# Transformer decoder block with capped causal attention, cross attention and rounded-weight FFN

A Trainium2 kernel in raw Bass, and a series of changes to it. Each change is traced through the code, then its result is given.

The kernel runs four groups of four batch items through causal self-attention with tanh-capped scores, cross attention and a gated feed-forward network. The tensor engine writes eight PSUM banks, and every use of a bank is numbered by `take` and guarded by its `filled` and `drained` semaphores. In parallel, 36 slabs of feed-forward weights pass through the six buffers of `q_w`: SP loads them, DVE prepares, Pool rounds, the scalar engine flags and SP stores them. The tables PREPARED, ROUNDED and FLAGGED state how many slabs each step handles in each turn (group, head group). Each engine runs its own instruction list, and semaphore counts alone order work across engines.

## The inputs

The reference program's inputs, by name, type and shape:

~~~text
x: float32 [16, 128, 512]
ctx_2048: float32 [16, 128, 512]
mask_BxS2_bk0: bool [16, 128]
L0_attn_Wq: float32 [512, 512]
L0_attn_bq: float32 [512]
L0_attn_Wk: float32 [512, 512]
L0_attn_bk: float32 [512]
L0_attn_Wv: float32 [512, 512]
L0_attn_bv: float32 [512]
L0_attn_Wo: float32 [512, 512]
L0_attn_bo: float32 [512]
L0_attn_alibi_slopes: float32 [16]
L0_ffn_gate_w: float32 [512, 1536]
L0_ffn_up_w: float32 [512, 1536]
L0_ffn_down_w: float32 [1536, 512]
L0_ffn_gate_scale: float32 [1536]
L0_ffn_up_scale: float32 [1536]
L0_ffn_down_scale: float32 [512]
~~~

## The kernel

This version passes the check below. Parts that the changes do not touch are left out, as marked.

~~~python
from contextlib import ExitStack
import concourse.bass as bass
from concourse import mybir
B, S, D, H, F = 16, 128, 512, 16, 1536
HD = D // H
P = 128
KT = D // P
GT = 4
G = B // GT
TG = GT * S
HG = H // 4
FT = F // P
EPS = 1e-5
CAP = 30.0
X_SCALE = float(D) ** -0.5
NEG = 1e30
UNBOUNDED = 3e38
EXPONENT_BITS = 0x7F800000
MIN_NORMAL = 2.0 ** -6
ROUNDER = 1.5 * 2.0 ** 20
OVERFLOWS = 2.0 ** 128 / 464.0
ALU = mybir.AluOpType
ACT = mybir.ActivationFunctionType
AX = mybir.AxisListType
F32 = mybir.dt.float32
F32R = mybir.dt.float32r
U32 = mybir.dt.uint32
I32 = mybir.dt.int32
U8 = mybir.dt.uint8
Q_BANK, K_BANK, S_BANK, C_BANK, E_BANK = 0, 1, 2, 6, 7
T2_BANK, RO_BANK, XS_BANK, PT_BANK = 2, 3, 4, 5
F_BANK = 5
Q_BUFS = 6
SLABS = 3 * FT
GU_SLABS = 2 * FT
PLACES = (4, 5, 10, 11, 0, 1, 6, 7, 2, 3, 8, 9)
DOWN_FIRST = 8
ROUNDED = ((4, 1, 1, 2), (4, 4, 0, 2), (3, 3, 0, 2), (2, 3, 0, 2))
FLAGGED = ((2, 1, 1, 2), (3, 5, 0, 2), (3, 3, 0, 2), (2, 4, 0, 2))
PREPARED = ((4, 2, 1, 2), (4, 4, 0, 2), (3, 3, 0, 2), (2, 3, 0, 2))
FIRST, REST, ALL = slice(0, P), slice(P, D), slice(0, D)
W_PARTS = ((0, FIRST), (1, FIRST), (0, REST), (1, REST), (2, ALL), (3, ALL))
V_PART, WO_PART = 4, 5
def slabs_at(table, g, hg):
    first = sum(map(sum, table[:g])) + sum(table[g][:hg])
    return range(first, first + table[g][hg])
def slabs_after(table):
    return range(sum(map(sum, table)), SLABS)
def build(nc, x, memT, mem, mask, wT, small, bo, gate_w, up_w, down_w, down_s, out):
    quantized = nc.dram_tensor("quantized", [SLABS, P, 512], F32).ap()
    with ExitStack() as ctx:
        def sb(name, shape, dt, where=ctx):
            return where.enter_context(nc.sbuf_tensor(name, shape, dt))
        def sem(name):
            return ctx.enter_context(nc.semaphore(name))
        bank = [ctx.enter_context(nc.psum_tensor(f"bank{n}", [P, 512], F32)) for n in range(8)]
        x_res = sb("x_res", [P, B, D], F32)
        xn2 = sb("xn2", [P, GT, D], F32)
        identity = sb("identity", [P, P], F32)
        bn = [sb(f"bn{n}", [P, GT, 6], F32) for n in range(2)]
        mv = [sb(f"mv{n}", [P, GT, 2], F32) for n in range(2)]
        var_eps = [sb(f"var_eps{n}", [P, GT], F32) for n in range(2)]
        rstd = [sb(f"rstd{n}", [P, GT], F32) for n in range(2)]
        minus_half = sb("minus_half", [P, GT], F32)
        shift = sb("shift", [P, GT], F32)
        small_c = sb("small_c", [P, 4 * HG + 2 * FT], F32)
        bq_c, bk_c, bv_c, slope_p = (small_c[:, n * HG:(n + 1) * HG] for n in range(4))
        gate_c, up_c = (small_c[:, 4 * HG + n * FT:4 * HG + (n + 1) * FT] for n in range(2))
        half_gate = sb("half_gate", [P, FT], F32)
        fuse_c = sb("fuse_c", [P, FT], F32)
        ones = sb("ones", [P, P], F32)
        sums_to = sb("sums_to", [P, GT, HD], F32)
        rec = sb("rec", [P, S], F32)
        flags = sb("flags", [P, GU_SLABS], F32)
        flag = sb("flag", [P, 1], F32)
        valid = sb("valid", [P, GT], F32)
        x_bias = sb("x_bias", [P, 2], F32)
        x_den = sb("x_den", [P, 2], F32)
# ... lines 79 to 91 left out
        R_WO, R_XT, R_CT, R_END = 12288, 16384, 20480, 24576
# ... lines 93 to 143 left out
        slope_step, bias_made = sem("slope_step"), sem("bias_made")
        w_hi_made, w_lo_made = sem("w_hi_made"), sem("w_lo_made")
        fuse_c_made = sem("fuse_c_made")
        bn_done, var_ready, eps_added, rstd_ready, xn_ready = (
            [sem(f"{name}{n}") for n in range(2)]
            for name in ("bn_done", "var_ready", "eps_added", "rstd_ready", "xn_ready"))
        filled = [sem(f"filled{n}") for n in range(8)]
        drained = [sem(f"drained{n}") for n in range(8)]
        xT_hi_ready = sem("xT_hi_ready")
        exped, masked = sem("exped"), sem("masked")
        spread, ctx_hi, ctx_lo = sem("spread"), sem("ctx_hi"), sem("ctx_lo")
        bo_added = sem("bo_added")
        shift_step, shift_made, bv_step = sem("shift_step"), sem("shift_made"), sem("bv_step")
        memT_loaded = [sem(f"memT_loaded{n}") for n in range(GT)]
        mem_loaded = [sem(f"mem_loaded{n}") for n in range(GT)]
        mask_step, mask_ready = sem("mask_step"), sem("mask_ready")
        xs_ready, xs_exped, xs_weight = sem("xs_ready"), sem("xs_exped"), sem("xs_weight")
        q_loaded = [sem(f"q_loaded{n}") for n in range(Q_BUFS)]
        q_stored = [sem(f"q_stored{n}") for n in range(Q_BUFS)]
        q_step, q_prepared, q_sum, q_rounded = sem("q_step"), sem("q_prepared"), sem("q_sum"), sem("q_rounded")
        q_over, q_flag, q_flagged, flag_summed = sem("q_over"), sem("q_flag"), sem("q_flagged"), sem("flag_summed")
        gu_loaded = [sem(f"gu_loaded{n}") for n in range(FT)]
        down_loaded, down_late_loaded, down_c_loaded = sem("down_loaded"), sem("down_late_loaded"), sem("down_c_loaded")
        x3_hi_ready, tanh_ready, f_hi_ready, f_lo_ready = (
            sem("x3_hi_ready"), sem("tanh_ready"), sem("f_hi_ready"), sem("f_lo_ready"))
# ... lines 169 to 172 left out
        def wait_filled(e, item):
            b, n = seat[item]
            e.wait_ge(filled[b], n + 1)
            return bank[b]
        def wait_drained(e, item):
            b, n = seat[item]
            e.wait_ge(drained[b], n + 1)
        def drain_sem(item):
            return drained[seat[item][0]]
        def token_tile(g, i):
            return x_res[:, g * GT + i, :]
# ... lines 184 to 188 left out
        def stored(n):
            return q_stored[n % Q_BUFS], 16 * (n // Q_BUFS + 1)
        def lane_two(g):
            return G - 1 + g
        block = ctx.enter_context(nc.Block())
        @block.tensor
        def _(pe):
            def take(item, b):
                seat[item] = (b, seated[b])
                if seated[b]:
                    pe.wait_ge(drained[b], seated[b])
                seated[b] += 1
                return bank[b], filled[b]
            def transposes(dst, src):
                for k in range(KT):
                    ins = pe.transpose(dst[:, k * S:(k + 1) * S], src[:, k * P:(k + 1) * P], identity[:])
                return ins
            def products(dst, pairs):
                for n, (stationary, moving) in enumerate(pairs):
                    ins = pe.matmul(dst, stationary, moving, start=(n == 0), stop=(n == len(pairs) - 1))
                return ins
            def turn_x(g, i, b):
                dst, done = take(("N", g, i), b)
                pe.wait_ge(xn_ready[0], g * GT + i + 1)
                transposes(dst, xn1[:, i, :]).then_inc(done, 1)
            def v_proj(g, i, b):
                wait_drained(pe, ("N", g, i))
                if g == 0:
                    pe.wait_ge(w_lo_made, V_PART + 1)
                dst, done = take(("V", g, i), b)
                t = slice(i * S, (i + 1) * S)
                products(dst[:], [p for k in range(KT) for p in (
                    (xT_hi[:, k, t], w_hi[:, 2, k]), (xT_hi[:, k, t], w_lo[:, 2, k]),
                    (xT_lo[:, k, t], w_hi[:, 2, k]))]).then_inc(done, 1)
            def wo_proj(g, i, b):
                pe.wait_ge(ctx_lo, (g + 1) * HG)
                if g == 0:
                    pe.wait_ge(w_lo_made, WO_PART + 1)
                dst, done = take(("WO", g, i), b)
                t = slice(i * S, (i + 1) * S)
                products(dst[:], [p for k in range(KT) for p in (
                    (cT_hi[:, k, t], wo_hi[:, k]), (cT_hi[:, k, t], wo_lo[:, k]),
                    (cT_lo[:, k, t], wo_hi[:, k]))]).then_inc(done, 1)
            def qk_proj(name, g, hg):
                m = "QK".index(name)
# ... lines 234 to 274 left out
            def context(g, hg):
# ... lines 276 to 281 left out
                for i in range(GT):
# ... lines 283 to 295 left out
                    if i == GT - 1:
                        ins.then_inc(done, 1)
            def cross(g, k, readout=RO_BANK):
                if 0 <= k - 3 < GT:
                    i = k - 3
                    dst, done = take(("RO", g, i), readout)
                    wait_drained(pe, ("PT", g, i))
                    pe.wait_ge(mem_loaded[i], 16 * (g + 1))
                    pe.matmul(dst[:], x_pT[:, i % 2, :], mem_sb[:, i, :], start=True, stop=True).then_inc(done, 1)
                if 0 <= k - 2 < GT:
                    i = k - 2
                    dst, done = take(("PT", g, i), PT_BANK)
                    pe.wait_ge(xs_exped, g * GT + i + 1)
                    pe.transpose(dst[:, 0:S], x_sc[:, i % 2, :], identity[:]).then_inc(done, 1)
                if 0 <= k - 1 < GT:
                    i = k - 1
                    dst, done = take(("XS", g, i), XS_BANK)
                    wait_drained(pe, ("T2", g, i))
                    pe.wait_ge(memT_loaded[i], 16 * (g + 1))
                    products(dst[:, 0:S], [(x2T[:, k_, :], memT_sb[:, i, k_, :]) for k_ in range(KT)]).then_inc(done, 1)
                if k < GT:
                    dst, done = take(("T2", g, k), T2_BANK)
                    pe.wait_ge(xn_ready[1], g * GT + k + 1)
                    transposes(dst, xn2[:, k, :]).then_inc(done, 1)
            def gate_up(g, f, banks):
                if f == 0:
                    for i in range(GT):
                        wait_drained(pe, ("N", G, i) if g == 0 else ("T3", g, i))
                if g == 0:
                    pe.wait_ge(gu_loaded[f], 16)
                for w, name in ((0, "G"), (1, "U")):
                    dst, done = take((name, g, f), banks[w])
                    products(dst[:], [(gu_w[:, PLACES[f], w, k], part[:, k]) for k in range(KT) for part in x3[g]])\
                        .then_inc(done, 1)
            def turn_x3(g, i, b):
                dst, done = take(("T3", g, i), b)
                pe.wait_ge(xn_ready[1], lane_two(g) * GT + i + 1)
                transposes(dst, xn2[:, i, :]).then_inc(done, 1)
            def down(g, i, b, first=0, last=FT):
                if first == 0:
                    take(("D", g, i), b)
                dst, done = bank[b], filled[b]
                t = slice(i * S, (i + 1) * S)
                for f in range(first, last):
                    if i == 0:
                        pe.wait_ge(f_lo_ready, g * FT + f + 1)
                    if g == 0 and i == 0 and f in (0, DOWN_FIRST):
                        pe.wait_ge(down_loaded if f == 0 else down_late_loaded, 16)
                    for n, part in enumerate((f_hi, f_lo)):
                        ins = pe.matmul(dst[:], part[:, f, t], down_q[:, f], start=(f + n == 0), stop=(f + n == FT))
                if last == FT:
                    ins.then_inc(done, 1)
            def bias_through():
                dst, done = take(("BO",), PT_BANK)
                pe.wait_ge(bv_step, KT)
                pe.matmul(dst[:], ones[:], ctxT[:], start=True, stop=True).then_inc(done, 1)
            def flag_sum():
                dst, done = take(("F",), F_BANK)
                pe.wait_ge(flag_summed, 1)
                pe.matmul(dst[:, 0:1], ones[:], flag[:], start=True, stop=True).then_inc(done, 1)
            pe.wait_ge(identity_made, 1)
            for i in range(GT):
                turn_x(0, i, S_BANK + i)
            first_qk("Q")
            first_qk("K")
            for g in range(G):
                scores(g, 0)
                qk_proj("Q", g, 1)
                if g >= 2:
                    cross(g - 2, 2)
                qk_proj("K", g, 1)
                if g >= 2:
                    cross(g - 2, 3)
                for i in range(GT):
                    v_proj(g, i, (C_BANK, E_BANK, Q_BANK, K_BANK)[i])
                    if g == 0 and i == 0:
                        bias_through()
                    if g >= 2 and i != 2:
                        cross(g - 2, (4, 5, None, 6)[i], RO_BANK if i < 3 else Q_BANK)
                context(g, 0)
                scores(g, 1)
                qk_proj("Q", g, 2)
                qk_proj("K", g, 2)
                if g:
                    for i in range(GT):
                        wo_proj(g - 1, i, (C_BANK, E_BANK, Q_BANK, K_BANK)[i])
                context(g, 1)
                scores(g, 2)
# ... lines 384 to 433 left out
        def _(sp):
            x_t = x.rearrange("b s d -> s b d")
            def weights(n):
                m, cols = W_PARTS[n]
                sp.dma_start(raw[m].rearrange("p (k n) -> p k n", k=KT)[:, :, cols],
                             wT[m].rearrange("(k p) n -> p k n", p=P)[:, :, cols]).then_inc(raw_loaded[n], 16)
            for i in range(GT):
                sp.dma_start(x_res[:, i, :], x_t[:, i, :]).then_inc(x_first_loaded[i], 16)
# ... lines 442 to 449 left out
            sp.dma_start(mask_u8[:].rearrange("p b s -> p (b s)"), mask.partition_broadcast(P)).then_inc(mask_loaded, 16)
            def load_slab(n):
                if n >= SLABS:
                    return
                dst = q_w[:, n % Q_BUFS, :]
                if n >= Q_BUFS:
                    sp.wait_ge(*stored(n - Q_BUFS))
                    sp.wait_ge(q_over, n - Q_BUFS + 1)
                if n < GU_SLABS:
                    src = (gate_w, up_w)[n % 2].rearrange("(k p) (f m) -> f p k m", p=P, m=P)[n // 2]
                    sp.dma_start(dst.rearrange("p (k m) -> p k m", k=KT), src).then_inc(q_loaded[n % Q_BUFS], 16)
                else:
                    src = down_w.rearrange("(f p) n -> f p n", p=P)[n - GU_SLABS]
                    sp.dma_start(dst, src).then_inc(q_loaded[n % Q_BUFS], 16)
            def store_slab(n):
                wait_rounded(sp, n)
                sp.dma_start(quantized[n], q_w[:, n % Q_BUFS, :]).then_inc(q_stored[n % Q_BUFS], 16)
            def load_memT(g, i):
                if g:
                    wait_filled(sp, ("XS", g - 1, i))
                else:
                    sp.wait_ge(w_lo_made, WO_PART + 1)
                sp.dma_start(memT_sb[:, i], memT[g * GT + i].rearrange("(k p) m -> p k m", p=P)).then_inc(memT_loaded[i], 16)
            def load_mem(g, i):
                if g:
                    wait_filled(sp, ("RO", g - 1, i))
                sp.dma_start(mem_sb[:, i, :], mem[g * GT + i]).then_inc(mem_loaded[i], 16)
            def load_gate_up(f):
                for n in (2 * f, 2 * f + 1):
                    sp.wait_ge(*stored(n))
                sp.dma_start(gu_w[:, PLACES[f]].rearrange("p w k n -> p w (k n)").bitcast(F32),
                             quantized[2 * f:2 * f + 2].rearrange("w p n -> p w n")).then_inc(gu_loaded[f], 16)
            for n in range(Q_BUFS):
                load_slab(n)
            for m in range(G - 1):
                sp.wait_ge(w_lo_made, m + 3)
                sp.dma_start(x_res[:, GT * (m + 1):GT * (m + 2), :], x_t[:, GT * (m + 1):GT * (m + 2), :])\
                    .then_inc(x_group_loaded[m + 1], 16)
            def slab_steps(slabs):
                for n in slabs:
                    store_slab(n)
                    load_slab(n + Q_BUFS)
            for g in range(G):
                for hg in range(HG):
                    slabs = slabs_at(ROUNDED, g, hg)
                    if hg == 0 and g == G - 1:
                        slab_steps(slabs[:2])
                        slabs = slabs[2:]
                        wait_filled(sp, ("V", g, GT - 1))
                        for f in range(4):
                            load_gate_up(f)
# ... lines 501 to 531 left out
        def _(pool):
            pool.memset(identity[:], 0.0).then_inc(consts_made, 1)
            pool.memset(ones[:], 1.0).then_inc(consts_made, 1)
            pool.memset(minus_half[:], -0.5).then_inc(consts_made, 1)
            pool.memset(sums_to[:], 0.0).then_inc(consts_made, 1)
            pool.iota(part_i[:], pattern=[[0, 1]], base=0, channel_multiplier=1).then_inc(part_made, 1)
            pool.iota(place_n[:], pattern=[[1, S]], base=0, channel_multiplier=0,
                      allow_small_or_imprecise_dtypes=True).then_inc(place_made, 1)
            pool.wait_ge(consts_made, 4)
            pool.affine_select(out=identity[:], in_=identity[:], compare_op=ALU.not_equal, fill=1.0,
# ... lines 542 to 551 left out
            def low_part(g, hg):
                m = g * HG + hg
                pool.wait_ge(ctx_hi, m + 1)
                pool.tensor_tensor(cT_lo[:, hg, :], ctxT[:], cT_hi[:, hg, :].bitcast(F32), ALU.subtract)\
                    .then_inc(ctx_lo, 1)
            def causal(g, hg):
                for j in range(4):
                    pool.wait_ge(exped, (g * HG + hg) * 4 + j + 1)
                    pool.affine_select(out=probs[:, j], in_=probs[:, j], compare_op=ALU.is_ge, fill=0.0,
                                       base=0, pattern=[[0, GT], [1, S]], channel_multiplier=-1).then_inc(masked, 1)
            def round_slabs(slabs):
                for n in slabs:
                    w, m = q_w[:, n % Q_BUFS, :], q_m[:, n % 2, :]
                    pool.wait_ge(q_prepared, n + 1)
                    pool.tensor_tensor(w, w, m, ALU.add).then_inc(q_sum, 1)
                    pool.wait_ge(q_sum, n + 1)
                    pool.tensor_tensor(w, w, m, ALU.subtract).then_inc(q_rounded, 1)
            def flag_slabs(slabs):
                for n in slabs:
                    if n >= GU_SLABS:
                        w = q_w[:, n % Q_BUFS, :]
                        pool.wait_ge(q_flag, n + 1)
                        pool.tensor_tensor(w, w, q_j[:, n % 2, :], ALU.add).then_inc(q_flagged, 1)
            def add_bo(g, i):
                pool.wait_ge(xn_ready[0], (g + 1) * GT)
                if g == 0:
                    wait_drained(pool, ("BO",))
                pool.tensor_tensor(token_tile(g, i), token_tile(g, i), bo_b[:], ALU.add).then_inc(bo_added, 1)
            pool.wait_ge(bits_cast, 1)
            pool.tensor_scalar(even[:], odd[:], -1.0, 1.0, ALU.mult, ALU.add).then_inc(slope_step, 1)
            pool.tensor_scalar(minus_odd[:], odd[:, 0:1], -1.0, 1.0, ALU.mult, ALU.mult).then_inc(slope_step, 1)
            for i in range(GT):
                pool.wait_ge(eps_added[0], i + 1)
                pool.tensor_tensor(rstd[0][:, i:i + 1], var_eps[0][:, i:i + 1], minus_half[:, i:i + 1], ALU.pow)\
                    .then_inc(first_rstd, 1)
            pool.wait_ge(small_loaded, 16)
            pool.tensor_scalar(slope_hi[:], slope_p[:], 1.0, 1.0, ALU.mult, ALU.mult).then_inc(slope_step, 1)
            pool.wait_ge(slope_step, 3)
            pool.tensor_tensor(slope_lo[:], slope_p[:], slope_hi[:].bitcast(F32), ALU.subtract).then_inc(slope_step, 1)
            pool.tensor_scalar(slope_part[:], slope_hi[:].bitcast(F32), even[:, 1:2], 1.0, ALU.mult, ALU.mult)\
                .then_inc(slope_step, 1)
            pool.wait_ge(slope_step, 5)
            pool.tensor_scalar(slope_lo[:], slope_lo[:], odd[:, 1:2], 1.0, ALU.mult, ALU.mult).then_inc(slope_step, 1)
            pool.wait_ge(slope_step, 6)
            pool.tensor_tensor(slope_part[:], slope_part[:], slope_lo[:], ALU.add).then_inc(slope_step, 1)
            pool.wait_ge(slope_step, 7)
            pool.tensor_scalar(in_left[:], slope_part[:], odd[:, 0:1], 1.0, ALU.mult, ALU.mult).then_inc(slope_step, 1)
            pool.tensor_scalar(in_right[:], slope_part[:], even[:, 0:1], 1.0, ALU.mult, ALU.mult).then_inc(slope_step, 1)
            for g in range(G):
                slabs = slabs_at(ROUNDED, g, 0)
                if g:
                    round_slabs(slabs[:1])
                causal(g, 0)
                if g:
                    low_part(g - 1, 3)
                    norm_scale(0, g + 1)
                    for i in range(2):
                        add_bo(g, i)
                    round_slabs(slabs[1:])
                else:
                    round_slabs(slabs)
                flag_slabs(slabs_at(FLAGGED, g, 0))
                slabs = slabs_at(ROUNDED, g, 1)
                if g:
                    round_slabs(slabs[:1])
                else:
                    norm_scale(0, g + 1)
                causal(g, 1)
                if g == 0:
                    low_part(g, 0)
                for i in range(2, GT) if g else range(2):
                    add_bo(g, i)
                round_slabs(slabs[1:] if g else slabs)
                flag_slabs(slabs_at(FLAGGED, g, 1))
                if g:
                    low_part(g, 0)
                if g:
                    norm_scale(1, g - 1)
                slabs = slabs_at(ROUNDED, g, 2)
                if g:
                    round_slabs(slabs[:1])
                causal(g, 2)
                low_part(g, 1)
                if g == 0:
                    add_bo(g, 2)
                round_slabs(slabs[1:] if g else slabs)
                flag_slabs(slabs_at(FLAGGED, g, 2))
                slabs = slabs_at(ROUNDED, g, 3)
                if g:
                    round_slabs(slabs[:1])
                causal(g, 3)
                low_part(g, 2)
                round_slabs(slabs[1:] if g else slabs)
                if g == 0:
                    add_bo(g, 3)
                flag_slabs(slabs_at(FLAGGED, g, 3))
            def ffn_low(g, f):
                pool.wait_ge(f_hi_ready, g * FT + f + 1)
                pool.tensor_tensor(f_lo[:, f, :], fused[:, f % 2, :], f_hi[:, f, :].bitcast(F32),
                                   ALU.subtract).then_inc(f_lo_ready, 1)
            late, flagged = slabs_after(ROUNDED), slabs_after(FLAGGED)
            ffn_low(0, 0)
            low_part(G - 1, 3)
            ffn_low(0, 1)
            round_slabs(late[:1])
            for f in range(2, FT):
                ffn_low(0, f)
# ... lines 659 to 670 left out
        def _(act):
            def weight_high(n):
                m, cols = W_PARTS[n]
                act.wait_ge(raw_loaded[n], 16)
                dst = w_hi[:, m] if m < 3 else wo_hi
                act.activation(dst[:, :, cols], raw[m].rearrange("p (k n) -> p k n", k=KT)[:, :, cols],
                               ACT.Copy).then_inc(w_hi_made, 1)
            def x_high(g, i):
                src = wait_filled(act, ("N", g, i))
                act.activation(xT_hi[:, :, i * S:(i + 1) * S], src[:].rearrange("p (k s) -> p k s", k=KT),
                               ACT.Copy).then_inc(xT_hi_ready, 1)
            def k_out(g, hg):
                src = wait_filled(act, ("K", g, hg))
                act.activation(kT[:], src[:], ACT.Identity, bias=bk_c[:, hg:hg + 1]).then_inc(drain_sem(("K", g, hg)), 1)
            def q_out(g, hg):
                src = wait_filled(act, ("Q", g, hg))
                act.activation(qT[:], src[:], ACT.Identity, bias=bq_c[:, hg:hg + 1]).then_inc(drain_sem(("Q", g, hg)), 1)
            def v_out(g, i):
                src = wait_filled(act, ("V", g, i))
                act.activation(v[:, i, :], src[:], ACT.Copy).then_inc(drain_sem(("V", g, i)), 1)
            def norm_apply(g):
                act.wait_ge(shift_made, 2 + g - 1)
                for i in range(GT):
                    act.activation(xn1[:, i, :], token_tile(g % G, i), ACT.Identity, bias=shift[:, i:i + 1],
                                   scale=rstd[0][:, i:i + 1]).then_inc(xn_ready[0], 1)
            def tanh(g, hg, j):
                src = wait_filled(act, ("S", g, hg, j))
                act.activation(probs[:, j].rearrange("p i s -> p (i s)"), src[:], ACT.Tanh,
                               scale=1.0 / (float(HD) ** 0.5 * CAP)).then_inc(drain_sem(("S", g, hg, j)), 1)
            def exp(g, hg, j):
                wait_drained(act, ("S", g, hg, j))
                act.activation(probs[:, j], probs[:, j], ACT.Exp, scale=CAP).then_inc(exped, 1)
            def context_high(g, hg):
                if g and hg == 0:
                    wait_filled(act, ("WO", g - 1, GT - 1))
                wait_drained(act, ("C", g, hg))
                act.activation(cT_hi[:, hg, :], ctxT[:], ACT.Copy).then_inc(ctx_hi, 1)
            def flag_slabs(slabs):
                for n in slabs:
                    w, over = q_w[:, n % Q_BUFS, :], q_j[:, n % 2, :]
                    act.wait_ge(q_rounded, n + 1)
                    if n - 2 >= GU_SLABS:
                        act.wait_ge(q_flagged, n - 2 - GU_SLABS + 1)
                    act.activation(over, w, ACT.Copy, scale=OVERFLOWS).then_inc(q_over, 1)
                    act.wait_ge(q_over, n + 1)
                    act.activation(over, over, ACT.Copy, scale=0.0,
                                   accum_out=flags[:, n:n + 1] if n < GU_SLABS else None).then_inc(q_flag, 1)
            def cross(g, k):
                if 0 <= k - 2 < GT:
                    i = k - 2
                    src = wait_filled(act, ("PT", g, i))
                    act.activation(x_pT[:, i % 2, :], src[:, 0:S], ACT.Copy).then_inc(drain_sem(("PT", g, i)), 1)
                if 0 <= k - 1 < GT:
                    n = (k - 1) % 2
                    act.wait_ge(xs_ready, g * GT + k)
                    act.activation(x_sc[:, n, :], x_sc[:, n, :], ACT.Exp, bias=x_bias[:, n:n + 1],
                                   accum_out=x_den[:, n:n + 1]).then_inc(xs_exped, 1)
                if k < GT:
                    src = wait_filled(act, ("T2", g, k))
                    act.activation(x2T[:].rearrange("p k s -> p (k s)"), src[:], ACT.Copy)\
                        .then_inc(drain_sem(("T2", g, k)), 1)
            def norm_first(i):
                act.wait_ge(shift_made, i + 1)
                act.activation(xn1[:, i, :], token_tile(0, i), ACT.Identity, bias=shift[:, i:i + 1],
                               scale=rstd[0][:, i:i + 1]).then_inc(xn_ready[0], 1)
# ... lines 736 to 816 left out
            def gate(g, f):
                src = wait_filled(act, ("G", g, f))
                act.activation(tanh_g[:, f % 2, :], src[:], ACT.Tanh, scale=half_gate[:, f:f + 1]).then_inc(tanh_ready, 1)
# ... lines 820 to 869 left out
        def _(dve):
            def norm_stats(lane, n, i, tile):
                dve.bn_stats(bn[lane][:, i, :], tile).then_inc(bn_done[lane], 1)
            def norm_moments(lane, n):
                for i in range(GT):
                    dve.wait_ge(bn_done[lane], n * GT + i + 1)
                    dve.bn_aggr(mv[lane][:, i, :], bn[lane][:, i, :]).then_inc(var_ready[lane], 1)
            def norm_apply(lane, n, g):
                dst = (xn1, xn2)[lane]
                dve.wait_ge(rstd_ready[lane], n + lane)
                for i in range(GT):
                    dve.tensor_scalar(dst[:, i, :], token_tile(g, i), mv[lane][:, i, 0:1], rstd[lane][:, i:i + 1],
                                      ALU.subtract, ALU.mult).then_inc(xn_ready[lane], 1)
# ... lines 883 to 888 left out
            def bias_out():
                src = wait_filled(dve, ("BO",))
                dve.wait_ge(bo_loaded, 16)
                dve.tensor_tensor(bo_b[:], src[:], bo_b[:], ALU.add).then_inc(drain_sem(("BO",)), 1)
            def norm_shift(g):
                dve.wait_ge(rstd_ready[0], g)
                dve.tensor_scalar(shift[:], mv[0][:, :, 0], -1.0, None, ALU.mult).then_inc(shift_step, 1)
                dve.wait_ge(shift_step, g - 1)
                dve.tensor_tensor(shift[:], shift[:], rstd[0][:], ALU.mult).then_inc(shift_made, 1)
            def wo_out(g, i):
                src = wait_filled(dve, ("WO", g, i))
                t = token_tile(g, i)
                dve.wait_ge(bo_added, g * GT + i + 1)
                dve.tensor_tensor(t, src[:], t, ALU.add).then_inc(drain_sem(("WO", g, i)), 1)
                wait_drained(dve, ("WO", g, i))
                norm_stats(1, g, i, t)
            def normalize_context(g, hg):
                m = g * HG + hg
                sums = wait_filled(dve, ("E", g, hg))
                dve.reciprocal(rec[:], sums[:, 0:S]).then_inc(drain_sem(("E", g, hg)), 1)
                wait_drained(dve, ("E", g, hg))
                if m:
                    dve.wait_ge(ctx_lo, m)
                for i in range(GT):
                    dve.stream_shuffle(ctxT[:, i * S:(i + 1) * S], rec[:], [i * HD // GT] * HD).then_inc(spread, 1)
                dve.wait_ge(spread, (m + 1) * GT)
                src = wait_filled(dve, ("C", g, hg))
                dve.tensor_tensor(ctxT[:], src[:], ctxT[:], ALU.mult).then_inc(drain_sem(("C", g, hg)), 1)
            def masks(g):
                if g == 0:
                    dve.wait_ge(mask_loaded, 16)
                dve.tensor_copy(mask_cap[:], mask_u8[:, g * GT:(g + 1) * GT, :]).then_inc(mask_step, 1)
                dve.wait_ge(mask_step, g + 1)
                dve.tensor_reduce(valid[:], mask_cap[:], AX.X, ALU.max).then_inc(mask_ready, 1)
                dve.wait_ge(mask_ready, 2 * g + 1)
                dve.tensor_scalar(mask_cap[:], mask_cap[:], UNBOUNDED, -NEG, ALU.mult, ALU.add).then_inc(mask_ready, 1)
            def cross(g, k):
                if 0 <= k - 3 < GT:
                    i = k - 3
                    n = i % 2
                    at = g * GT + i
                    dve.wait_ge(xs_exped, at + 1)
                    dve.reciprocal(x_rec[:, n:n + 1], x_den[:, n:n + 1]).then_inc(xs_weight, 1)
                    dve.wait_ge(xs_weight, 2 * at + 1)
                    dve.tensor_tensor(x_w[:, n:n + 1], x_rec[:, n:n + 1], valid[:, i:i + 1], ALU.mult).then_inc(xs_weight, 1)
                    dve.wait_ge(xs_weight, 2 * at + 2)
                    src = wait_filled(dve, ("RO", g, i))
                    t = token_tile(g, i)
                    dve.scalar_tensor_tensor(t, src[:], x_w[:, n:n + 1], t, ALU.mult, ALU.add)\
                        .then_inc(drain_sem(("RO", g, i)), 1)
                if 0 <= k - 1 < GT:
                    i = k - 1
                    n = i % 2
                    src = wait_filled(dve, ("XS", g, i))
                    dve.wait_ge(mask_ready, 2 * g + 2)
                    dve.scalar_tensor_tensor(x_sc[:, n, :], src[:, 0:S], X_SCALE, mask_cap[:, i, :], ALU.mult,
                                             ALU.min).then_inc(drain_sem(("XS", g, i)), 1)
                    wait_drained(dve, ("XS", g, i))
                    dve.tensor_reduce(x_bias[:, n:n + 1], x_sc[:, n, :], AX.X, ALU.max, negate=True)\
                        .then_inc(xs_ready, 1)
            def prepare_slabs(slabs):
                for n in slabs:
                    w, m = q_w[:, n % Q_BUFS, :], q_m[:, n % 2, :]
                    dve.wait_ge(q_loaded[n % Q_BUFS], 16 * (n // Q_BUFS + 1))
                    if n > 1:
                        dve.wait_ge(q_rounded, n - 1)
                    dve.tensor_scalar(m.bitcast(U32), w.bitcast(U32), EXPONENT_BITS, None, ALU.bitwise_and).then_inc(q_step, 1)
                    dve.wait_ge(q_step, n + 1)
                    dve.tensor_scalar(m, m, MIN_NORMAL, ROUNDER, ALU.max, ALU.mult).then_inc(q_prepared, 1)
            def weight_low(n):
                m, cols = W_PARTS[n]
                dve.wait_ge(w_hi_made, n + 1)
                hi, lo = (w_hi[:, m], w_lo[:, m]) if m < 3 else (wo_hi, wo_lo)
                dve.tensor_tensor(lo[:, :, cols], raw[m].rearrange("p (k n) -> p k n", k=KT)[:, :, cols],
                                  hi[:, :, cols].bitcast(F32), ALU.subtract).then_inc(w_lo_made, 1)
            dve.wait_ge(part_made, 1)
            dve.tensor_scalar(bits_i[:, 0:1], part_i[:], 1, None, ALU.bitwise_and).then_inc(bits_made, 1)
            dve.tensor_scalar(bits_i[:, 1:2], part_i[:], 2, 1, ALU.bitwise_and, ALU.logical_shift_right).then_inc(bits_made, 1)
            dve.wait_ge(bits_made, 2)
            dve.tensor_copy(odd[:], bits_i[:]).then_inc(bits_cast, 1)
            def first_shift(i):
                dve.wait_ge(first_rstd, i + 1)
                dve.tensor_scalar(shift[:, i:i + 1], mv[0][:, i, 0:1], rstd[0][:, i:i + 1], -1.0, ALU.mult, ALU.mult)\
                    .then_inc(shift_made, 1)
            for i in range(GT):
                dve.wait_ge(x_first_loaded[i], 16)
# ... lines 975 to 977 left out
                dve.wait_ge(var_ready[0], i + 1)
                dve.tensor_scalar(var_eps[0][:, i:i + 1], mv[0][:, i, 1:2], EPS, None, ALU.add).then_inc(eps_added[0], 1)
                if 1 <= i < 3:
                    first_shift(i - 1)
            dve.wait_ge(xn_ready[0], 2)
            for i in range(2, GT):
                dve.wait_ge(first_rstd, i + 1)
                dve.tensor_scalar(xn1[:, i, :], token_tile(0, i), mv[0][:, i, 0:1], rstd[0][:, i:i + 1],
                                  ALU.subtract, ALU.mult).then_inc(xn_ready[0], 1)
            x_low(0, 0)
            x_low(0, 1)
            weight_low(0)
            x_low(0, 2)
            x_low(0, 3)
            weight_low(1)
            dve.wait_ge(slope_step, 9)
            dve.wait_ge(place_made, 1)
            for hg in range(HG):
                dve.tensor_scalar(bias_l[:, hg, :], place_n[:], even[:, 0:1], in_left[:, hg:hg + 1], ALU.mult, ALU.add)\
                    .then_inc(bias_made, 1)
                dve.tensor_scalar(bias_r[:, hg, :], place_n[:], minus_odd[:], in_right[:, hg:hg + 1], ALU.mult, ALU.add)\
                    .then_inc(bias_made, 1)
            for n in range(2, V_PART + 1):
                weight_low(n)
            dve.wait_ge(small_loaded, 16)
            dve.tensor_scalar(half_gate[:], gate_c[:], 0.5, None, ALU.mult).then_inc(fuse_c_made, 1)
            dve.tensor_tensor(fuse_c[:], gate_c[:], up_c[:], ALU.mult).then_inc(fuse_c_made, 1)
            dve.wait_ge(fuse_c_made, 2)
            dve.tensor_scalar(fuse_c[:], fuse_c[:], 0.5, None, ALU.mult).then_inc(fuse_c_made, 1)
            for k in range(KT):
                rows = raw[3][:, k * D:(k + 1) * D]
                if k == 0:
                    dve.wait_ge(raw_loaded[WO_PART], 16)
                    dve.tensor_scalar(ctxT[:], rows, bv_c[:, k:k + 1], None, ALU.mult).then_inc(bv_step, 1)
                else:
                    dve.wait_ge(bv_step, k)
                    dve.scalar_tensor_tensor(ctxT[:], rows, bv_c[:, k:k + 1], ctxT[:], ALU.mult, ALU.add)\
                        .then_inc(bv_step, 1)
            def next_stats(g):
                if g < G:
                    dve.wait_ge(x_group_loaded[g], 16)
                for i in range(GT):
                    norm_stats(0, g, i, token_tile(g % G, i))
                norm_moments(0, g)
            for g in range(G):
                if g:
                    normalize_context(g - 1, 3)
                slabs = slabs_at(PREPARED, g, 0)
                if g >= 2:
                    cross(g - 2, 2)
                    prepare_slabs(slabs[:1])
                    cross(g - 2, 3)
                    prepare_slabs(slabs[1:2])
                    cross(g - 2, 4)
                    prepare_slabs(slabs[2:3])
                    cross(g - 2, 5)
                    prepare_slabs(slabs[3:])
                    cross(g - 2, 6)
                    masks(g - 1)
                else:
                    if g:
                        masks(g - 1)
                    prepare_slabs(slabs[:2])
                    if g == 0:
                        weight_low(WO_PART)
                        bias_out()
                    prepare_slabs(slabs[2:])
                    if g == 0:
                        next_stats(1)
                normalize_context(g, 0)
                slabs = slabs_at(PREPARED, g, 1)
                if g == 0:
                    norm_apply(0, 1, 1)
                    prepare_slabs(slabs)
                else:
                    norm_shift(g + 1)
                    prepare_slabs(slabs[:1])
                    wo_out(g - 1, 0)
                    prepare_slabs(slabs[1:2])
                    wo_out(g - 1, 1)
                    prepare_slabs(slabs[2:])
                    wo_out(g - 1, 2)
                    wo_out(g - 1, 3)
                    norm_moments(1, g - 1)
                if g == G - 1:
                    dve.wait_ge(q_flag, GU_SLABS)
                    dve.tensor_reduce(flag[:], flags[:], AX.X, ALU.add).then_inc(flag_summed, 1)
                normalize_context(g, 1)
                if g:
# ... lines 1067 to 1090 left out
            def fuse(g, f):
# ... lines 1092 to 1100 left out
                dve.scalar_tensor_tensor(fused[:, f % 2, :], ups[:], fuse_c[:, f:f + 1], silu2[:, f % 2, :],
                                         ALU.mult, ALU.mult).then_inc(drain_sem(("U", g, f)), 1)
            def y_out(g):
                for i in range(GT):
# ... lines 1105 to 1108 left out
                    if t >= 2:
                        dve.wait_ge(y_stored[t % 2], 16 * (t // 2))
                    dve.tensor_tensor(y_sb[:, t % 2, :], src[:], down_c[:], ALU.mult).then_inc(drain_sem(("D", g, i)), 1)
                    wait_drained(dve, ("D", g, i))
                    dve.tensor_tensor(y_sb[:, t % 2, :], y_sb[:, t % 2, :], token_tile(g, i), ALU.add).then_inc(y_ready, 1)
            late = slabs_after(PREPARED)
            fuse(0, 0)
# ... lines 1116 to 1157 left out
def kernel(**inputs):
# ... lines 1159 to 1162 left out
    def per_partition(vector):
        return np.ascontiguousarray(vector.reshape(-1, P).T)
# ... lines 1165 to 1180 left out
    args = [nc.dram_tensor(k, v.shape, mybir.dt.from_np(v.dtype), kind="ExternalInput").ap()
            for k, v in arrays.items()]
    out = nc.dram_tensor("out", (B, S, D), F32, kind="ExternalOutput").ap()
# ... lines 1184 to 1187 left out
~~~

## The check

Each version is built for the chip and then run in the instruction-level simulator with its race detector on. The run must end, and the outputs must be finite and agree with the reference within bounds. A version can fail by a data race (a PSUM bank conflict among them), a semaphore race, a deadlock, NaN or inf, wrong values, a read of memory that it has not written, or a refusal by the build. The simulator fills memory that was never written with NaN and refuses most reads of bytes that still belong to an earlier tile.

## Change 1, to the kernel above

This one passes the check and is taken as given; a later change starts from it.

~~~diff
--- before.py
+++ after.py
@@ -368,7 +368,7 @@
                     cross(g - 2, 3)
                 for i in range(GT):
                     v_proj(g, i, (C_BANK, E_BANK, Q_BANK, K_BANK)[i])
-                    if g == 0 and i == 0:
+                    if g == 0 and i == 2:
                         bias_through()
                     if g >= 2 and i != 2:
                         cross(g - 2, (4, 5, None, 6)[i], RO_BANK if i < 3 else Q_BANK)
~~~

## Change 2, to the kernel above

This one passes the check and is taken as given; a later change starts from it.

~~~diff
--- before.py
+++ after.py
@@ -63,6 +63,8 @@
         rstd = [sb(f"rstd{n}", [P, GT], F32) for n in range(2)]
         minus_half = sb("minus_half", [P, GT], F32)
         shift = sb("shift", [P, GT], F32)
+        bv_hi = sb("bv_hi", [P, KT], F32R)
+        bv_lo = sb("bv_lo", [P, KT], F32R)
         small_c = sb("small_c", [P, 4 * HG + 2 * FT], F32)
         bq_c, bk_c, bv_c, slope_p = (small_c[:, n * HG:(n + 1) * HG] for n in range(4))
         gate_c, up_c = (small_c[:, 4 * HG + n * FT:4 * HG + (n + 1) * FT] for n in range(2))
~~~

## Change 3, on top of change 1

~~~diff
--- before.py
+++ after.py
@@ -36,7 +36,7 @@
 PLACES = (4, 5, 10, 11, 0, 1, 6, 7, 2, 3, 8, 9)
 DOWN_FIRST = 8
 ROUNDED = ((4, 1, 1, 2), (4, 4, 0, 2), (3, 3, 0, 2), (2, 3, 0, 2))
-FLAGGED = ((2, 1, 1, 2), (3, 5, 0, 2), (3, 3, 0, 2), (2, 4, 0, 2))
+FLAGGED = ((2, 1, 1, 2), (4, 5, 0, 2), (2, 5, 0, 2), (2, 4, 0, 1))
 PREPARED = ((4, 2, 1, 2), (4, 4, 0, 2), (3, 3, 0, 2), (2, 3, 0, 2))
 FIRST, REST, ALL = slice(0, P), slice(P, D), slice(0, D)
 W_PARTS = ((0, FIRST), (1, FIRST), (0, REST), (1, REST), (2, ALL), (3, ALL))
@@ -63,6 +63,8 @@
         rstd = [sb(f"rstd{n}", [P, GT], F32) for n in range(2)]
         minus_half = sb("minus_half", [P, GT], F32)
         shift = sb("shift", [P, GT], F32)
+        bv_hi = sb("bv_hi", [P, KT], F32R)
+        bv_lo = sb("bv_lo", [P, KT], F32R)
         small_c = sb("small_c", [P, 4 * HG + 2 * FT], F32)
         bq_c, bk_c, bv_c, slope_p = (small_c[:, n * HG:(n + 1) * HG] for n in range(4))
         gate_c, up_c = (small_c[:, 4 * HG + n * FT:4 * HG + (n + 1) * FT] for n in range(2))
@@ -153,7 +155,7 @@
         exped, masked = sem("exped"), sem("masked")
         spread, ctx_hi, ctx_lo = sem("spread"), sem("ctx_hi"), sem("ctx_lo")
         bo_added = sem("bo_added")
-        shift_step, shift_made, bv_step = sem("shift_step"), sem("shift_made"), sem("bv_step")
+        shift_step, shift_made, bv_split = sem("shift_step"), sem("shift_made"), sem("bv_split")
         memT_loaded = [sem(f"memT_loaded{n}") for n in range(GT)]
         mem_loaded = [sem(f"mem_loaded{n}") for n in range(GT)]
         mask_step, mask_ready = sem("mask_step"), sem("mask_ready")
@@ -346,9 +348,11 @@
                 if last == FT:
                     ins.then_inc(done, 1)
             def bias_through():
+                pe.wait_ge(bv_split, 2)
+                pe.wait_ge(w_lo_made, WO_PART + 1)
                 dst, done = take(("BO",), PT_BANK)
-                pe.wait_ge(bv_step, KT)
-                pe.matmul(dst[:], ones[:], ctxT[:], start=True, stop=True).then_inc(done, 1)
+                products(dst[:], [(part[:, k:k + 1].to_broadcast([P, P]), w[:, k]) for k in range(KT)
+                                  for part, w in ((bv_hi, wo_hi), (bv_hi, wo_lo), (bv_lo, wo_hi))]).then_inc(done, 1)
             def flag_sum():
                 dst, done = take(("F",), F_BANK)
                 pe.wait_ge(flag_summed, 1)
@@ -610,6 +614,8 @@
                     round_slabs(slabs[1:])
                 else:
                     round_slabs(slabs)
+                    for i in range(GT):
+                        add_bo(g, i)
                 flag_slabs(slabs_at(FLAGGED, g, 0))
                 slabs = slabs_at(ROUNDED, g, 1)
                 if g:
@@ -619,9 +625,11 @@
                 causal(g, 1)
                 if g == 0:
                     low_part(g, 0)
-                for i in range(2, GT) if g else range(2):
-                    add_bo(g, i)
-                round_slabs(slabs[1:] if g else slabs)
+                    round_slabs(slabs)
+                else:
+                    for i in range(2, GT):
+                        add_bo(g, i)
+                    round_slabs(slabs[1:])
                 flag_slabs(slabs_at(FLAGGED, g, 1))
                 if g:
                     low_part(g, 0)
@@ -632,8 +640,6 @@
                     round_slabs(slabs[:1])
                 causal(g, 2)
                 low_part(g, 1)
-                if g == 0:
-                    add_bo(g, 2)
                 round_slabs(slabs[1:] if g else slabs)
                 flag_slabs(slabs_at(FLAGGED, g, 2))
                 slabs = slabs_at(ROUNDED, g, 3)
@@ -642,8 +648,6 @@
                 causal(g, 3)
                 low_part(g, 2)
                 round_slabs(slabs[1:] if g else slabs)
-                if g == 0:
-                    add_bo(g, 3)
                 flag_slabs(slabs_at(FLAGGED, g, 3))
             def ffn_low(g, f):
                 pool.wait_ge(f_hi_ready, g * FT + f + 1)
@@ -1002,17 +1006,11 @@
             dve.wait_ge(small_loaded, 16)
             dve.tensor_scalar(half_gate[:], gate_c[:], 0.5, None, ALU.mult).then_inc(fuse_c_made, 1)
             dve.tensor_tensor(fuse_c[:], gate_c[:], up_c[:], ALU.mult).then_inc(fuse_c_made, 1)
+            dve.tensor_copy(bv_hi[:], bv_c[:]).then_inc(bv_split, 1)
+            dve.wait_ge(bv_split, 1)
+            dve.tensor_tensor(bv_lo[:], bv_c[:], bv_hi[:].bitcast(F32), ALU.subtract).then_inc(bv_split, 1)
             dve.wait_ge(fuse_c_made, 2)
             dve.tensor_scalar(fuse_c[:], fuse_c[:], 0.5, None, ALU.mult).then_inc(fuse_c_made, 1)
-            for k in range(KT):
-                rows = raw[3][:, k * D:(k + 1) * D]
-                if k == 0:
-                    dve.wait_ge(raw_loaded[WO_PART], 16)
-                    dve.tensor_scalar(ctxT[:], rows, bv_c[:, k:k + 1], None, ALU.mult).then_inc(bv_step, 1)
-                else:
-                    dve.wait_ge(bv_step, k)
-                    dve.scalar_tensor_tensor(ctxT[:], rows, bv_c[:, k:k + 1], ctxT[:], ALU.mult, ALU.add)\
-                        .then_inc(bv_step, 1)
             def next_stats(g):
                 if g < G:
                     dve.wait_ge(x_group_loaded[g], 16)
@@ -1033,25 +1031,24 @@
                     cross(g - 2, 5)
                     prepare_slabs(slabs[3:])
                     cross(g - 2, 6)
-                    masks(g - 1)
-                else:
-                    if g:
-                        masks(g - 1)
+                else:
                     prepare_slabs(slabs[:2])
                     if g == 0:
                         weight_low(WO_PART)
-                        bias_out()
                     prepare_slabs(slabs[2:])
                     if g == 0:
                         next_stats(1)
+                        bias_out()
+                if g:
+                    masks(g - 1)
                 normalize_context(g, 0)
                 slabs = slabs_at(PREPARED, g, 1)
                 if g == 0:
                     norm_apply(0, 1, 1)
-                    prepare_slabs(slabs)
                 else:
                     norm_shift(g + 1)
-                    prepare_slabs(slabs[:1])
+                prepare_slabs(slabs[:1])
+                if g:
                     wo_out(g - 1, 0)
                     prepare_slabs(slabs[1:2])
                     wo_out(g - 1, 1)
~~~

The change computes the bias product from `bv_hi` and `bv_lo` on the tensor engine, moves `add_bo`, `bias_out` and `masks`, shares a `prepare_slabs(slabs[:1])` call among all groups, and edits FLAGGED. Two things are to be checked: whether `prepare_slabs` still covers every slab that PREPARED gives each turn of group 0, and whether each `q_rounded` wait in `flag_slabs` can be met under the new FLAGGED.

`PREPARED[0][1]` is 2, so `slabs_at(PREPARED, 0, 1)` holds slabs 4 and 5. The shared call passes `slabs[:1]`, slab 4; the calls with `slabs[1:2]` and `slabs[2:]` now serve only groups with `g` above 0. The ranges of `slabs_at` are disjoint, so no other turn prepares slab 5. Slabs 0 to 4 bring `q_step` and `q_prepared` to 5. Slab 6 then brings `q_step` to 6, and `dve.wait_ge(q_step, n + 1)` asks for 7. The missing count was slab 5's, so DVE stands there and `q_prepared` stays at 5. Pool's turn (0, 2) rounds slab 5 and waits for `q_prepared` 6. Neither engine moves again.

The new FLAGGED puts slabs 28 to 31 in turn (3, 1), where ROUNDED has covered slabs 0 to 30. Pool's `flag_slabs` there waits for `q_flag` 32, which needs `q_rounded` 32, and Pool rounds slab 31 in turn (3, 3), behind that wait. This second circle comes later: row 0 is unchanged, and slab 5 stops the kernel in group 0.

Verdict: it deadlocks.

Result: the version deadlocked.

~~~text
DeadlockException: Deadlock detected!
simulate(): machine quiescent with 36 timeline(s) still parked — deadlock:
  core 0 I-3974: parked on SemWait { wait: SyncWait { sync_type: semaphore, id: 195, ant_name: Some("q_over"), wait_mode: sem_ge_imm, wait_value: Some(5), wait_reg: None }, receive_overhead_ns: 0 }
  core 0 I-4360: parked on SemWait { wait: SyncWait { sync_type: semaphore, id: 192, ant_name: Some("q_prepared"), wait_mode: sem_ge_imm, wait_value: Some(6), wait_reg: None }, receive_overhead_ns: 35 }
  core 0 I-4362: parked on DeviceAcquire { device: Engine { engine: Pool, component: WAIT_STAGE }, role: OTHER, parts: DeviceParts { mask: 65535, mode: 0 } }
  core 0 I-4364: parked on DeviceAcquire { device: Engine { engine: Pool, component: WAIT_STAGE }, role: OTHER, parts: DeviceParts { mask: 65535, mode: 0 } }
[cut]
~~~

## Change 4, on top of change 2

~~~diff
--- before.py
+++ after.py
@@ -155,7 +155,7 @@
         exped, masked = sem("exped"), sem("masked")
         spread, ctx_hi, ctx_lo = sem("spread"), sem("ctx_hi"), sem("ctx_lo")
         bo_added = sem("bo_added")
-        shift_step, shift_made, bv_step = sem("shift_step"), sem("shift_made"), sem("bv_step")
+        shift_step, shift_made, bv_split = sem("shift_step"), sem("shift_made"), sem("bv_split")
         memT_loaded = [sem(f"memT_loaded{n}") for n in range(GT)]
         mem_loaded = [sem(f"mem_loaded{n}") for n in range(GT)]
         mask_step, mask_ready = sem("mask_step"), sem("mask_ready")
@@ -348,9 +348,11 @@
                 if last == FT:
                     ins.then_inc(done, 1)
             def bias_through():
+                pe.wait_ge(bv_split, 2)
+                pe.wait_ge(w_lo_made, WO_PART + 1)
                 dst, done = take(("BO",), PT_BANK)
-                pe.wait_ge(bv_step, KT)
-                pe.matmul(dst[:], ones[:], ctxT[:], start=True, stop=True).then_inc(done, 1)
+                products(dst[:], [(part[:, k:k + 1].to_broadcast([P, P]), w[:, k]) for k in range(KT)
+                                  for part, w in ((bv_hi, wo_hi), (bv_hi, wo_lo), (bv_lo, wo_hi))]).then_inc(done, 1)
             def flag_sum():
                 dst, done = take(("F",), F_BANK)
                 pe.wait_ge(flag_summed, 1)
@@ -370,7 +372,7 @@
                     cross(g - 2, 3)
                 for i in range(GT):
                     v_proj(g, i, (C_BANK, E_BANK, Q_BANK, K_BANK)[i])
-                    if g == 0 and i == 0:
+                    if g == 0 and i == 2:
                         bias_through()
                     if g >= 2 and i != 2:
                         cross(g - 2, (4, 5, None, 6)[i], RO_BANK if i < 3 else Q_BANK)
@@ -612,6 +614,8 @@
                     round_slabs(slabs[1:])
                 else:
                     round_slabs(slabs)
+                    for i in range(GT):
+                        add_bo(g, i)
                 flag_slabs(slabs_at(FLAGGED, g, 0))
                 slabs = slabs_at(ROUNDED, g, 1)
                 if g:
@@ -621,9 +625,11 @@
                 causal(g, 1)
                 if g == 0:
                     low_part(g, 0)
-                for i in range(2, GT) if g else range(2):
-                    add_bo(g, i)
-                round_slabs(slabs[1:] if g else slabs)
+                    round_slabs(slabs)
+                else:
+                    for i in range(2, GT):
+                        add_bo(g, i)
+                    round_slabs(slabs[1:])
                 flag_slabs(slabs_at(FLAGGED, g, 1))
                 if g:
                     low_part(g, 0)
@@ -634,8 +640,6 @@
                     round_slabs(slabs[:1])
                 causal(g, 2)
                 low_part(g, 1)
-                if g == 0:
-                    add_bo(g, 2)
                 round_slabs(slabs[1:] if g else slabs)
                 flag_slabs(slabs_at(FLAGGED, g, 2))
                 slabs = slabs_at(ROUNDED, g, 3)
@@ -644,8 +648,6 @@
                 causal(g, 3)
                 low_part(g, 2)
                 round_slabs(slabs[1:] if g else slabs)
-                if g == 0:
-                    add_bo(g, 3)
                 flag_slabs(slabs_at(FLAGGED, g, 3))
             def ffn_low(g, f):
                 pool.wait_ge(f_hi_ready, g * FT + f + 1)
@@ -1004,17 +1006,11 @@
             dve.wait_ge(small_loaded, 16)
             dve.tensor_scalar(half_gate[:], gate_c[:], 0.5, None, ALU.mult).then_inc(fuse_c_made, 1)
             dve.tensor_tensor(fuse_c[:], gate_c[:], up_c[:], ALU.mult).then_inc(fuse_c_made, 1)
+            dve.tensor_copy(bv_hi[:], bv_c[:]).then_inc(bv_split, 1)
+            dve.wait_ge(bv_split, 1)
+            dve.tensor_tensor(bv_lo[:], bv_c[:], bv_hi[:].bitcast(F32), ALU.subtract).then_inc(bv_split, 1)
             dve.wait_ge(fuse_c_made, 2)
             dve.tensor_scalar(fuse_c[:], fuse_c[:], 0.5, None, ALU.mult).then_inc(fuse_c_made, 1)
-            for k in range(KT):
-                rows = raw[3][:, k * D:(k + 1) * D]
-                if k == 0:
-                    dve.wait_ge(raw_loaded[WO_PART], 16)
-                    dve.tensor_scalar(ctxT[:], rows, bv_c[:, k:k + 1], None, ALU.mult).then_inc(bv_step, 1)
-                else:
-                    dve.wait_ge(bv_step, k)
-                    dve.scalar_tensor_tensor(ctxT[:], rows, bv_c[:, k:k + 1], ctxT[:], ALU.mult, ALU.add)\
-                        .then_inc(bv_step, 1)
             def next_stats(g):
                 if g < G:
                     dve.wait_ge(x_group_loaded[g], 16)
@@ -1035,17 +1031,16 @@
                     cross(g - 2, 5)
                     prepare_slabs(slabs[3:])
                     cross(g - 2, 6)
-                    masks(g - 1)
-                else:
-                    if g:
-                        masks(g - 1)
+                else:
                     prepare_slabs(slabs[:2])
                     if g == 0:
                         weight_low(WO_PART)
-                        bias_out()
                     prepare_slabs(slabs[2:])
                     if g == 0:
                         next_stats(1)
+                        bias_out()
+                if g:
+                    masks(g - 1)
                 normalize_context(g, 0)
                 slabs = slabs_at(PREPARED, g, 1)
                 if g == 0:
~~~

The change computes the bias product with matmuls of `bv_hi` and `bv_lo` against `wo_hi` and `wo_lo`, issued later, and moves `bias_out` after `next_stats(1)` and group 0's `add_bo` calls earlier. Two things are to be checked: whether Pool's wait for the `BO` drain depends on nothing Pool issues after it, and whether `bv_split` and `w_lo_made` cover every operand `bias_through` reads.

Pool's `add_bo(0, 0)` waits for the `("BO",)` drain, which DVE gives in `bias_out`. Ahead of it DVE prepares slabs 0 to 3; slabs 2 and 3 wait for `q_rounded` 1 and 2, and Pool's `round_slabs(slabs)` stands before the `add_bo` loop. `next_stats(1)` needs `x_group_loaded[1]`, which SP starts at `w_lo_made` 3. `bias_through` waits for `w_lo_made` 6, and `weight_low(WO_PART)` is also ahead of `bias_out`. What Pool issues later serves later work: `norm_scale(0, 1)` serves `norm_apply(0, 1, 1)`, `causal(0, 1)` serves `context(0, 1)`, and `low_part(0, 0)` serves `normalize_context(0, 1)` and `wo_proj` in group 1. No circle forms.

`bv_split` has two increments, the copy into `bv_hi` and the subtraction into `bv_lo`, and both follow the wait on `small_loaded`; the count 2 covers both tensors. `weight_low` is called six times, so `w_lo_made` 6 means that all six have completed. Part 5 wrote `wo_lo` and had waited for `w_hi_made` 6, which covers `wo_hi`. The twelve products read these four tensors and no longer `ctxT`.

Verdict: it passes the check.

Result: the version passed the check.

## Change 5, on top of change 4

~~~diff
--- before.py
+++ after.py
@@ -35,9 +35,9 @@
 GU_SLABS = 2 * FT
 PLACES = (4, 5, 10, 11, 0, 1, 6, 7, 2, 3, 8, 9)
 DOWN_FIRST = 8
-ROUNDED = ((4, 1, 1, 2), (4, 4, 0, 2), (3, 3, 0, 2), (2, 3, 0, 2))
-FLAGGED = ((2, 1, 1, 2), (3, 5, 0, 2), (3, 3, 0, 2), (2, 4, 0, 2))
-PREPARED = ((4, 2, 1, 2), (4, 4, 0, 2), (3, 3, 0, 2), (2, 3, 0, 2))
+ROUNDED = ((0, 2, 1, 2), (4, 4, 0, 2)) + ((4, 3, 0, 2),) * (G - 2)
+FLAGGED = ((0, 0, 1, 1), (4, 5, 0, 2)) + ((3, 5, 0, 2),) * (G - 2)
+PREPARED = ((2, 1, 1, 2), (4, 4, 0, 2)) + ((4, 3, 0, 2),) * (G - 2)
 FIRST, REST, ALL = slice(0, P), slice(P, D), slice(0, D)
 W_PARTS = ((0, FIRST), (1, FIRST), (0, REST), (1, REST), (2, ALL), (3, ALL))
 V_PART, WO_PART = 4, 5
@@ -372,7 +372,7 @@
                     cross(g - 2, 3)
                 for i in range(GT):
                     v_proj(g, i, (C_BANK, E_BANK, Q_BANK, K_BANK)[i])
-                    if g == 0 and i == 2:
+                    if g == 0 and i == 1:
                         bias_through()
                     if g >= 2 and i != 2:
                         cross(g - 2, (4, 5, None, 6)[i], RO_BANK if i < 3 else Q_BANK)
@@ -483,8 +483,6 @@
                     sp.wait_ge(*stored(n))
                 sp.dma_start(gu_w[:, PLACES[f]].rearrange("p w k n -> p w (k n)").bitcast(F32),
                              quantized[2 * f:2 * f + 2].rearrange("w p n -> p w n")).then_inc(gu_loaded[f], 16)
-            for n in range(Q_BUFS):
-                load_slab(n)
             for m in range(G - 1):
                 sp.wait_ge(w_lo_made, m + 3)
                 sp.dma_start(x_res[:, GT * (m + 1):GT * (m + 2), :], x_t[:, GT * (m + 1):GT * (m + 2), :])\
@@ -614,8 +612,6 @@
                     round_slabs(slabs[1:])
                 else:
                     round_slabs(slabs)
-                    for i in range(GT):
-                        add_bo(g, i)
                 flag_slabs(slabs_at(FLAGGED, g, 0))
                 slabs = slabs_at(ROUNDED, g, 1)
                 if g:
@@ -1001,7 +997,7 @@
                     .then_inc(bias_made, 1)
                 dve.tensor_scalar(bias_r[:, hg, :], place_n[:], minus_odd[:], in_right[:, hg:hg + 1], ALU.mult, ALU.add)\
                     .then_inc(bias_made, 1)
-            for n in range(2, V_PART + 1):
+            for n in range(2, len(W_PARTS)):
                 weight_low(n)
             dve.wait_ge(small_loaded, 16)
             dve.tensor_scalar(half_gate[:], gate_c[:], 0.5, None, ALU.mult).then_inc(fuse_c_made, 1)
@@ -1032,23 +1028,20 @@
                     prepare_slabs(slabs[3:])
                     cross(g - 2, 6)
                 else:
-                    prepare_slabs(slabs[:2])
-                    if g == 0:
-                        weight_low(WO_PART)
-                    prepare_slabs(slabs[2:])
                     if g == 0:
                         next_stats(1)
                         bias_out()
+                    prepare_slabs(slabs)
                 if g:
                     masks(g - 1)
                 normalize_context(g, 0)
                 slabs = slabs_at(PREPARED, g, 1)
                 if g == 0:
                     norm_apply(0, 1, 1)
-                    prepare_slabs(slabs)
                 else:
                     norm_shift(g + 1)
-                    prepare_slabs(slabs[:1])
+                prepare_slabs(slabs[:1])
+                if g:
                     wo_out(g - 1, 0)
                     prepare_slabs(slabs[1:2])
                     wo_out(g - 1, 1)
~~~

The change rewrites the three slab tables, issues `bias_through` after the second `v_proj`, reorders DVE's early calls, and deletes SP's opening `load_slab` loop and Pool's group-0 `add_bo` loop. Two things are to be checked: whether `load_slab` is issued for each slab whose `q_loaded` count `prepare_slabs` awaits, and whether `add_bo` runs for every tile whose `bo_added` count `wo_out` awaits.

The deleted loop called `load_slab` for slabs 0 to 5. The printed caller that remains, `slab_steps`, runs `store_slab(n)` and then `load_slab(n + Q_BUFS)`, so its first load is slab 6. `store_slab(0)` begins with `wait_rounded(sp, 0)`, and `load_slab(6)` needs `q_over` 1, which `flag_slabs` raises only after `q_rounded` 1. Rounding slab 0 needs `q_prepared` 1, and DVE's `prepare_slabs` in turn (0, 0) first waits for `q_loaded[0]` 16, a count that only a load raises. SP, DVE and Pool close the circle. `normalize_context(0, 0)` stands behind DVE's wait, so `("C", 0, 0)` is never drained from `C_BANK`, `context_high(0, 0)` cannot raise `ctx_hi`, and Pool stops in `low_part(0, 0)`.

`add_bo` now runs for groups 1 to 3, 12 increments of `bo_added`. `wo_out` for group 0 would count group 1's additions as its own, its tiles never get `bo_b`, and group 3 asks for 13 to 16. This second fault is met later: the first `wo_out` stands in group 1, which DVE never reaches.

Verdict: it deadlocks.

Result: the version deadlocked.

~~~text
DeadlockException: Deadlock detected!
simulate(): machine quiescent with 38 timeline(s) still parked — deadlock:
  core 0 I-351: parked on SemWait { wait: SyncWait { sync_type: semaphore, id: 154, ant_name: Some("drained6"), wait_mode: sem_ge_imm, wait_value: Some(2), wait_reg: None }, receive_overhead_ns: 12 }
  core 0 I-3945: parked on SemWait { wait: SyncWait { sync_type: semaphore, id: 194, ant_name: Some("q_rounded"), wait_mode: sem_ge_imm, wait_value: Some(1), wait_reg: None }, receive_overhead_ns: 0 }
  core 0 I-4310: parked on SemWait { wait: SyncWait { sync_type: semaphore, id: 160, ant_name: Some("ctx_hi"), wait_mode: sem_ge_imm, wait_value: Some(1), wait_reg: None }, receive_overhead_ns: 35 }
[cut]
~~~
